# A change to a kernel

A Trainium2 kernel in raw Bass. Each change is traced through the code before it is run; then its result is given, and at the end why.

## The inputs

From the reference program:

~~~python
kernel_name = 'mk_prb_d2_jaxref_r8_3b51f5'
~~~

The reference program's inputs, by name, type and shape:

~~~text
L0_attn_x: float32 [1, 2048, 128]
L0_attn_gamma: float32 [128]
L0_attn_w_q: float32 [128, 1024]
L0_attn_w_kv: float32 [128, 2048]
L0_attn_null_kv: float32 [16, 4, 64]
L0_attn_q_scale: float32 [64]
L0_attn_k_scale: float32 [64]
L0_attn_w_out: float32 [1024, 128]
L0_ffn_ln_g: float32 [128]
L0_ffn_ln_b: float32 [128]
L0_ffn_Wr: float32 [128, 7]
L0_ffn_W1: float32 [7, 128, 512]
L0_ffn_W3: float32 [7, 128, 512]
L0_ffn_W2: float32 [7, 512, 128]
L0_ffn_W1s: float32 [128, 512]
L0_ffn_W3s: float32 [128, 512]
L0_ffn_W2s: float32 [512, 128]
L1_attn_W_q: float32 [128, 128]
L1_attn_b_q: float32 [128]
L1_attn_W_k: float32 [128, 128]
L1_attn_b_k: float32 [128]
L1_attn_W_v: float32 [128, 128]
L1_attn_b_v: float32 [128]
L1_attn_W_o: float32 [128, 128]
L1_attn_b_o: float32 [128]
L1_ffn_Wg: float32 [128, 8]
L1_ffn_W1: float32 [8, 128, 512]
L1_ffn_b1: float32 [8, 512]
L1_ffn_W2: float32 [8, 512, 128]
L1_ffn_b2: float32 [8, 128]
~~~

## The kernel

This version passes the check below. Parts that the changes do not touch are left out, as marked.

~~~python
from contextlib import ExitStack
from dataclasses import dataclass
import numpy as np
import concourse.bass as bass
from concourse import mybir
ALU = mybir.AluOpType
ACT = mybir.ActivationFunctionType
F32 = mybir.dt.float32
F16 = mybir.dt.float16
BF16 = mybir.dt.bfloat16
U32 = mybir.dt.uint32
I32 = mybir.dt.int32
AX_X = mybir.AxisListType.X
P = 128
D = 128
T = 2048
NT = T // P
QW = 512
NQB = T // QW
TPQ = QW // P
EPS = 1e-5
BIG = 1e30
E = 8
F = 512
FC = F // P
CAP0 = 366
CAP1 = 2 * 2 * T // E
ROUTED = (E - 1, E)
BLOCK_W = (CAP0, QW)
BLOCKS_PER = (1, CAP1 // QW)
SLOTS = (ROUTED[0] * CAP0, ROUTED[1] * CAP1)
# ... lines 32 to 36 left out
NULLS = 2
KW = NULLS + T
ROW_ONE = 64
ROW_POS = 96
ALIBI_REF = QW // 2
H1 = 16
# ... lines 43 to 49 stand in the diff
    count = [0]
    def link(ins):
        count[0] += 1
        ins.then_inc(sem, 1)
        eng.wait_ge(sem, count[0])
    return link
CHUNKS = [(qt, c, QW * c, min(QW * (c + 1), P * (qt + 1))) for qt in range(NT) for c in range(qt // TPQ + 1)]
NCH = len(CHUNKS)
# ... lines 58 to 63 left out
def spread_weighed(items, costs, first, last, room):
    out = [[] for _ in room]
    total, have = sum(costs), sum(room[first:last + 1])
    slot, used, limit = first, 0, room[first]
# ... lines 68 to 76 left out
def layer_norm(link, dve, src, dst, cen, sq, col, last, var_ready, rstd_ready, turn):
    wide = [P, NT, D]
# ... lines 79 to 86 left out
def pick_top(link, dve, logits, best, eq, cand, first, mask, expert_less):
    wide = [P, NT, E]
# ... lines 89 to 95 left out
def prepare(nc, mem, layer, dram):
    routed = E - 1 if layer == 0 else E
    capacity = CAP0 if layer == 0 else CAP1
    with ExitStack() as ctx:
        def sb(name, shape, dt=F32):
            return ctx.enter_context(nc.sbuf_tensor(f"{name}_{layer}", shape, dt))
        def sem(name):
            return ctx.enter_context(nc.semaphore(f"{name}_{layer}"))
# ... lines 104 to 119 left out
        before = sb("before", [P, 2 * NT, E])
# ... lines 121 to 125 left out
        turned = [ctx.enter_context(nc.psum_tensor(f"turned{n}_{layer}", [P, QW], F32)) for n in range(NQB)]
# ... lines 127 to 131 left out
        step = sem("step")
# ... lines 133 to 167 left out
        def _(sp):
# ... lines 169 to 183 left out
            if layer == 0:
# ... lines 185 to 190 left out
                for n in range(2):
                    rows = mem.expert_in[n][0:SLOTS[n], :].rearrange("r d -> (r d)").rearrange("(p a) -> p a", p=P)
# ... lines 193 to 204 left out
        def _(dve):
# ... lines 206 to 227 left out
            if layer == 0:
# ... lines 229 to 235 left out
                ks = mem.scales[0:DH0, 1:2]
# ... lines 237 to 239 left out
                for dst, src in ((mem.null_hi, nk_hi), (mem.null_lo, nk_lo)):
                    view = src[:, :].rearrange("d (p a n) -> d p a n", a=2, n=NULLS)
# ... lines 242 to 293 left out
            keep, slot = keep_slot[:, 0, :], keep_slot[:, 1, :]
# ... lines 295 to 383 left out
def combine(dve, mem, layer, back, gathered, combined, part=0, parts=1):
# ... lines 385 to 392 left out
def experts(nc, mem, layer, dram, beside=None):
    with ExitStack() as ctx:
        def sb(name, shape, dt=F32):
            return ctx.enter_context(nc.sbuf_tensor(f"f_{name}_{layer}", shape, dt))
        def sem(name):
            return ctx.enter_context(nc.semaphore(f"f_{name}_{layer}"))
        def banks(name, n):
            return [ctx.enter_context(nc.psum_tensor(f"f_{name}{k}_{layer}", [P, QW], F32)) for k in range(n)]
        gated = layer == 0
        routed, width, per = ROUTED[layer], BLOCK_W[layer], BLOCKS_PER[layer]
        tiles = [(at, min(P, width - at)) for at in range(0, width, P)]
        shared = NQB if gated else 0
        step_blocks = 2 * per
# ... lines 406 to 413 left out
        rows = [sb(f"rows{k}", [P, TPQ, D]) for k in range(2)]
# ... lines 415 to 421 left out
        loaded = [sem("loaded0"), mem.shared_loaded if gated else sem("loaded1")]
        rows_loaded = [sem(f"rows_loaded{k}") for k in range(2)]
        turned = sem("turned")
# ... lines 425 to 430 left out
        stored = [sem(f"stored{k}") for k in range(2)]
        block = ctx.enter_context(nc.Block())
        per_load = 16 * 3
        whole, odd = divmod(width, P)
        row_dmas = 16 * (2 if odd else 1)
        d_w1 = dram["w1_0" if gated else "w1_1"]
        d_w2 = dram["w2_0" if gated else "w2_1"]
        in_rows = mem.expert_in[layer][0:SLOTS[layer], :].rearrange("(g r) d -> g r d", r=width)
# ... lines 439 to 452 stand in the diff
            flat_block = dram_block.rearrange("o r d -> (o r) d")
            yield sb_rows[:, 0:whole, :], flat_block[0:P * whole, :].rearrange("(c p) d -> p c d", p=P)
            if odd:
                yield sb_rows[0:odd, whole, :], flat_block[P * whole:width, :]
        @block.sync
        def _(sp):
            def load(k, e):
                sp.dma_start(w1[k][:, :], flat(d_w1[bass.ds(e, 1), :, :])).then_inc(loaded[k], 16)
                sp.dma_start(w2[k][:, :, :].rearrange("p c d -> p (c d)"), flat(d_w2[bass.ds(e, 1), :, :])).then_inc(loaded[k], 16)
                if gated:
                    sp.dma_start(w3[k][:, :], flat(dram["w3_0"][bass.ds(e, 1), :, :])).then_inc(loaded[k], 16)
                else:
                    sp.dma_start(b1[k][:, :], flat(dram["b1_1"][bass.ds(e, 1), :, :])).then_inc(loaded[k], 16)
# ... lines 466 to 468 left out
            def store_rows(n, g):
                sp.wait_ge(y_read, g + (shared + 1 + 2))
                for here, there in pieces(result[n % 2], out_rows[bass.ds(g, 1), :, :]):
                    sp.dma_start(there, here).then_inc(stored[n % 2], 16)
            def step(i, blocks):
                for n in range(blocks):
                    g = i * step_blocks + n
                    if is_block(g + 2):
                        sp.wait_ge(turned, g + 1)
# ... lines 478 to 513 left out
        def _(pe):
            def turn_rows(i, n):
# ... lines 516 to 519 left out
                mm.then_inc(turned, 1)
# ... lines 521 to 528 left out
            def down(k, b, where, ready, free, after_tile=None):
                pe.wait_ge(hidden_ready, ready)
                pe.wait_ge(y_read, free)
                for at, count in where:
                    for f in range(FC):
                        mm = pe.matmul(ps_y[b][0:count, at:at + D], hidden[:, b, f, at:at + count],
                                       w2[k][:, f, :], start=(f == 0), stop=(f == FC - 1))
                    if after_tile:
                        after_tile()
# ... lines 538 to 547 stand in the diff
                    src = x_t[n % 2][:, 0:width]
                    if n % per == 0:
                        pe.wait_ge(loaded[k], (i + (k if gated else 0)) * per_load + per_load)
                    pe.wait_ge(x_ready, g + 1)
                    for f in range(FC):
                        up(k, src, width, f, g * FC + (shared * FC + f - 1) if n > 0 or f >= 2 else None)
                        if f == 0 and is_block(g + 1):
                            turn_rows(*((i, n + 1) if n + 1 < step_blocks else (i + 1, 0)))
# ... lines 556 to 560 left out
            if gated:
                pe.wait_ge(loaded[1], per_load)
# ... lines 563 to 573 left out
        def _(act):
# ... lines 575 to 583 left out
            def step(i, blocks):
                for n in range(blocks):
                    g = i * step_blocks + n
                    k = n // per
                    if not gated and n % per == 0:
                        act.wait_ge(loaded[k], i * per_load + per_load)
# ... lines 590 to 597 left out
        def _(dve):
# ... lines 599 to 602 left out
            def turn_x(g, b):
                dve.wait_ge(turned, g + 1)
                if gated:
                    dve.tensor_scalar(x_t[b][:, 0:width], ps_x[b][:, 0:width], mem.vecs[:, 1:2], mem.vecs[:, 2:3],
                                      ALU.mult, ALU.add).then_inc(x_ready, 1)
                else:
                    dve.tensor_copy(x_t[b][:, 0:width], ps_x[b][:, 0:width]).then_inc(x_ready, 1)
            def take(b, done, before):
                dve.wait_ge(down_done, done)
                dve.wait_ge(stored[b], before)
                for here, there in ([(result[b][:, 0:whole, :], ps_y[b][:, 0:P * whole])] +
                                    ([(result[b][0:odd, whole:whole + 1, :], ps_y[b][0:odd, P * whole:P * whole + D])] if odd else [])):
                    ins = dve.tensor_copy(here.rearrange("p c d -> p (c d)"), there)
                ins.then_inc(y_read, 1)
            def add_shared(q):
                dve.wait_ge(down_done, q + 1)
# ... lines 619 to 628 stand in the diff
                        if f == 1 and is_block(g + 1):
                            turn_x(g + 1, (n + 1) % 2)
                        if gated:
                            gate_unit(n % 2, width, f, g * FC + (shared * FC + f + 1))
                        along(1 if f != 1 or n == 0 else 1 + TPQ)
                        if f == FC - 1 and n > 0:
                            take((n - 1) % 2, g + shared, i * (per * row_dmas) + ((n - 1) // 2 + 1) * row_dmas)
                along(TPQ)
                take((blocks - 1) % 2, g + (shared + 1), i * (per * row_dmas) + ((blocks - 1) // 2 + 1) * row_dmas)
            if beside:
                beside.clear(dve)
            dve.memset(result[0][:, 0, 0:1], 0.0).then_inc(y_read, 2)
            dve.memset(result[0][:, 0, 1:2], 0.0).then_inc(stored[0], row_dmas)
            dve.memset(result[1][:, 0, 0:1], 0.0).then_inc(stored[1], row_dmas)
# ... lines 643 to 659 left out
WINDOW = 32
WPC = QW // WINDOW
NW = NULLS + T // WINDOW
TAB_W = KT0 + NQB * NW
NPROB = 4
# ... lines 665 to 699 left out
class Ring0:
    def __init__(self, last=None):
        self.at, self.counts = 0, [0, 0]
        self.last = list(last or [None] * RING0)
    def put(self, kind, what, acts=False):
        bank = self.at % RING0
        unit = Unit(kind, what, self.at, sum(self.counts), acts, self.counts[acts], self.last[bank])
# ... lines 707 to 715 left out
def mask_half(mem, a, h, start, stop):
    rows = slice(P // 2 * a, P // 2 * a + P // 2)
# ... lines 718 to 722 left out
def mask_queries(pe, mem, blocks):
    for h in range(2):
        lo, last = P // 2 * h, []
# ... lines 726 to 743 left out
    for qb in range(NQB - 1):
# ... lines 745 to 811 left out
    for _, _, _, one, two in slots0(first, last)[0]:
        for unit in one + two:
# ... lines 814 to 817 left out
def attention0(nc, mem, dram):
    with ExitStack() as ctx:
        def sb(name, shape, dt=F32):
            return ctx.enter_context(nc.sbuf_tensor(f"a0_{name}", shape, dt))
        def sem(name):
            return ctx.enter_context(nc.semaphore(f"a0_{name}"))
# ... lines 824 to 850 left out
        neg_max = sb("neg_max", [P, 2 * TPQ], F16)
        max_row = [sb(f"max_row{k}", [2 * TPQ, P], F16) for k in range(2)]
        back = [mem.y, mem.hT[:, :].rearrange("p (t d) -> p t d", d=D)]
        ps_st = [ctx.enter_context(nc.psum_tensor(f"a0_st{k}", [P, 2, QW], F32)) for k in range(2)]
# ... lines 855 to 858 left out
        zeroed = sem("zeroed")
# ... lines 860 to 863 left out
        ring_full = sem("ring_full")
# ... lines 865 to 877 left out
        neg_step = sem("neg_step")
        neg_ready = sem("neg_ready")
# ... lines 880 to 886 left out
        def bank_of(unit):
            return ring[unit.at % RING0]
# ... lines 889 to 1122 left out
        def _(act):
# ... lines 1124 to 1128 left out
            def take(unit, base, count=0):
# ... lines 1130 to 1145 left out
                elif kind == "trans":
                    x, k, g = what
                    dst, at = ((q_hi, 0), (k_hi, NULLS))[k]
# ... lines 1149 to 1155 left out
            def step(i, first=False, last=False):
                base = base0(i)
                for n, x, s, one, two in slots0(first, last)[0]:
# ... lines 1159 to 1162 left out
                    if x < 2:
                        qb, kb = SLOTS0[s]
                        c0, r = first_col0(qb, kb), kb - TPQ * qb
# ... lines 1166 to 1197 left out
        def _(pool):
            def add(i, n, x, s, first, last):
                qb, kb = SLOTS0[s]
                r, c0 = kb - TPQ * qb, first_col0(qb, kb)
# ... lines 1202 to 1207 left out
                if kb == 1:
                    if qb >= 2 or x == 1 or not first:
                        pool.wait_ge(pv_done, slots - s + ENDS0[(qb + 2) % NQB] + 1 - (NS0 if qb < 2 else 0))
                    before = prob[:, (s - 1) % NPROB, :, :]
# ... lines 1212 to 1220 left out
            def step(i, first=False, last=False):
# ... lines 1222 to 1248 left out
        def _(dve):
            def take(unit, base, pair, i):
                kind, what, bank = unit.kind, unit.what, bank_of(unit)
# ... lines 1252 to 1256 left out
                elif kind == "max":
                    x, a, c = what
                    qt, n, lo, hi = CHUNKS[c]
                    at, count = NULLS + WPC * n, (hi - lo) // WINDOW
# ... lines 1261 to 1278 left out
            def negate(x, qb, pair, done):
                dve.wait_ge(done_v, done)
                count = NULLS + WPC * (qb + 1)
# ... lines 1282 to 1285 left out
                dve.reduce_max(neg_max[:, :], level[:, :, :, 0:count].rearrange("p a j n -> p (a j) n"), AX_X,
                               negate=True).then_inc(neg_ready, 1)
            def sums(pair, g):
                dve.wait_ge(sq_done, pair * NQB + g + 1)
                view = sq[:, g % 2, :, :].rearrange("p t (g d) -> p (t g) d", d=DH0)
                dve.reduce_sum(ssq[:, 4 * TPQ * g:4 * TPQ * (g + 1)], view, AX_X).then_inc(ss_done, 1)
            def inverse_roots(pair):
                done = 0
                def link(ins):
                    nonlocal done
                    done += 1
                    ins.then_inc(newton_step, 1)
                    dve.wait_ge(newton_step, pair * NEWTON_STEPS + done)
                dve.wait_ge(ss_done, pair * NQB + NQB)
                half, square = newton[:, 0, :], newton[:, 1, :]
# ... lines 1301 to 1309 left out
            def normalise(pair, g):
                rows = raw[:, TPQ * g:TPQ * g + TPQ, :].rearrange("p t (g d) -> p t g d", d=DH0)
# ... lines 1312 to 1320 left out
            def step(i, first=False, last=False):
# ... lines 1322 to 1374 left out
EARLY1 = [c for c in range(NCH) if CHUNKS[c][0] < NT - TPQ]
NEG_AT1 = {len(LATE1) - 1: (0, LAST_QB)}
for qb1 in range(LAST_QB):
    NEG_AT1[len(LATE1) + max(n for n, c in enumerate(EARLY1) if CHUNKS[c][0] // TPQ == qb1)] = (1, qb1)
TURN_AT1 = {(s1 + 1) % NS1: (ahead1 if s1 + 1 < NS1 else ahead1 - 1, qb1) for s1, (ahead1, qb1) in NEG_AT1.items()}
TURNS_BEFORE1 = LAST_QB
# ... lines 1381 to 1391 stand in the diff
    n: int
    g: int
    s: int
    chunk: tuple
    others: list
def slots1():
    at, out = TURNS_BEFORE1, []
    for n in range(ALL1 + TAIL1):
        g, s = divmod(n, NS1)
# ... lines 1401 to 1411 left out
        for qb, end in enumerate(ENDS1):
            for kind, after in (("out", OUT_AFTER1), ("trans", TRANS_AFTER1), ("proj", PROJ_AFTER1)):
                whose, where = divmod(n - end - after, NS1)
                if where == 0 and 0 <= whose < GROUPS and (kind == "out" or whose == GROUPS - 1):
                    others.append((kind, (whose, qb), at))
                    at += 1
        out.append(Slot1(n, g, s, chunk, others))
    for kind in ("trans", "proj"):
        if not any(o[0] == kind and o[1][1] == LAST_QB for slot in out for o in slot.others):
# ... lines 1421 to 1427 stand in the diff
        def sem(name):
            return ctx.enter_context(nc.semaphore(f"p1_{name}"))
        w, bias, rope = mem.w_qkv1, mem.b_qkv1, mem.rope
        raw = sb("raw", [P, NT, 3 * P])
        a_cos = sb("a_cos", [P, NT, 64])
# ... lines 1433 to 1449 stand in the diff
        block = ctx.enter_context(nc.Block())
        @block.sync
        def _(sp):
            for r in range(1, 4):
# ... lines 1454 to 1463 stand in the diff
            for t in range(NT):
                if t >= 2:
# ... lines 1466 to 1497 stand in the diff
            dve.wait_ge(raw_ready, NT)
# ... lines 1499 to 1555 stand in the diff
    table, rows = mem.turned_tables[(h - a) % HPG1], slice(32 * a, 32 * a + 32)
    return table[rows, 0:P], table[rows, lo:hi]
def max_heads1(pe, mem, own, x, c, heads, banks, full, done, free):
    qt, _, lo, hi = CHUNKS[c]
    diag = hi == P * (qt + 1)
# ... lines 1561 to 1567 stand in the diff
    if diag:
        for h in range(4):
            for a, bank in zip(heads, banks):
                select, mask = quarter(mem, a, h, P + 32 * h, 2 * P)
                mm = pe.matmul(bank[:, hi - lo - P + 32 * h:hi - lo], select, mask, start=False, stop=h == 3)
                if h == 3:
                    mm.then_inc(full, 1)
def max_reduce1(dve, own, a, c, bank, full, wanted, done):
    qt, n, lo, hi = CHUNKS[c]
# ... lines 1577 to 1612 stand in the diff
        def sem(name):
            return ctx.enter_context(nc.semaphore(f"a1_{name}"))
        qs, ks, maxima = own.qs, own.ks, own.maxima
        prob = sb("prob", [P, 2, HPG1, QW])
        sums = sb("sums", [P, 2, QW])
        heads = sb("heads", [P, NT, H1 * FOLD1])
# ... lines 1619 to 1627 stand in the diff
        ring = own.ps_mx + [ctx.enter_context(nc.psum_tensor("a1_mx2", [P, QW], F32))]
        gathered = sem("gathered")
        combined = sem("combined")
        loaded = own.loaded
        st_full = sem("st_full")
# ... lines 1633 to 1639 stand in the diff
        row_loaded = [sem(f"row_loaded{qb}") for qb in range(NQB)]
        fin_step = sem("fin_step")
        norm_ready = sem("norm_ready")
        stored = sem("stored")
        block = ctx.enter_context(nc.Block())
        def bank_of(at):
            return ring[at % RING1]
        def first_col(s):
            qb, kt = SLOTS1[s]
            return max(P * (kt - TPQ * qb), 0)
        def nth_block(g, qb):
            return NQB * g + qb
        @block.sync
        def _(sp):
            def turn_row(g, qb, done):
                sp.wait_ge(ring_done, done)
                for a in range(HPG1):
                    sp.dma_start(qs[g % 2][32 * a:32 * a + 1, QW * qb:QW * qb + QW].rearrange("o (t p) -> o t p", p=P),
                                 max_row[qb % 2][TPQ * a:TPQ * a + TPQ, :]).then_inc(row_loaded[qb], 16)
            for qb in range(TURNS_BEFORE1):
                turn_row(0, qb, qb + 1)
            for slot in slots1():
                for kind, (g, qb), at in slot.others:
                    if kind == "turn":
                        turn_row(g, qb, at + 1)
                    if kind == "proj":
                        sp.wait_ge(ring_done, at + 1)
                        sp.dma_start(out[QW * qb:QW * qb + QW, :].rearrange("(t p) d -> p t d", p=P),
# ... lines 1668 to 1674 stand in the diff
            gather(pool, mem, 1, back, gathered)
            weights = mem.weights[1][:, :].unsqueeze(2).to_broadcast([P, CHOICES, D])
            pool.tensor_tensor(back[:, :, :], back[:, :, :], weights, ALU.mult).then_inc(combined, 1)
            for k in range(2):
                pool.wait_ge(combined, k + 1)
                pool.tensor_tensor(mem.acc[:, :, :], mem.acc[:, :, :], back[:, NT * k:NT * k + NT, :],
                                   ALU.add).then_inc(combined, 1)
        @block.tensor
        def _(pe):
            turned_at = {}
            def wait_bank(at):
                if at >= RING1:
                    pe.wait_ge(ring_done, at - RING1 + 1)
# ... lines 1688 to 1695 stand in the diff
                max_heads1(pe, mem, own, g % 2, c, MAX_ORDER1[2 * half:2 * half + 2], [bank_of(p) for p in places],
                           ring_full, ring_done, [p - RING1 + 1 if p >= RING1 else None for p in places])
            def scores(g, s, half):
                (qb, kt), c0 = SLOTS1[s], first_col(s)
# ... lines 1700 to 1707 stand in the diff
                        select, mask = quarter(mem, a, h, 3 * P, 3 * P + wide)
                        mm = pe.matmul(ps_st[half][:, a % 2, c0:c0 + wide], select, mask, start=False, stop=h == 3)
                mm.then_inc(st_full, 1)
            def weighted(m):
                g, s = divmod(m, NS1)
                (qb, kt), c0 = SLOTS1[s], first_col(s)
                pe.wait_ge(exp_done, 2 * m + 2)
                if kt == 0 and m > 0:
                    pe.wait_ge(ot_read, nth_block(g, qb))
# ... lines 1717 to 1720 left out
            def unit(kind, g, qb, at):
                bank = bank_of(at)
# ... lines 1723 to 1726 left out
                if kind == "out":
                    pe.wait_ge(ot_read, nth_block(g, qb) + 1)
# ... lines 1729 to 1745 left out
            for slot in slots1():
# ... lines 1747 to 1752 left out
                if n < ALL1:
                    if s == 0:
                        pe.wait_ge(loaded[g % 2], 16 * GROUP_LOADS * (g // 2 + 1))
                    if SLOTS1[s][1] == 0:
                        pe.wait_ge(row_loaded[SLOTS1[s][0]], 16 * HPG1 * (g + 1))
                    for half in range(2):
                        if n >= 1:
                            pe.wait_ge(exp_done, 2 * n - 1 + half)
# ... lines 1761 to 1768 left out
        def _(act):
# ... lines 1770 to 1772 left out
            for n in range(ALL1):
                (qb, kt), c0 = SLOTS1[n % NS1], first_col(n % NS1)
                for half in range(2):
                    act.wait_ge(st_full, 2 * n + half + 1)
                    if half == 0 and n >= 2:
                        act.wait_ge(pv_done, n - 1)
                    act.activation(prob[:, n % 2, 2 * half:2 * half + 2, c0:QW], ps_st[half][:, :, c0:QW], ACT.Exp,
                                   scale=SCALE1).then_inc(exp_done, 1)
                if kt == 0 and n > 0:
                    take_out(n, (qb - 1) % NQB)
            take_out(ALL1, LAST_QB)
        @block.vector
        def _(dve):
# ... lines 1786 to 1800 stand in the diff
                view = heads[:, tiles, :].rearrange("p t (h f) -> p t h f", f=FOLD1)
                dve.reciprocal(rden[:, :, :], view[:, :, :, DH1]).then_inc(fin_step, 1)
                dve.wait_ge(fin_step, qb + 1)
                dve.tensor_tensor(normed[:, :, :].rearrange("p t (h f) -> p t h f", f=DH1), view[:, :, :, 0:DH1],
                                  rden[:, :, :].unsqueeze(3).to_broadcast([P, TPQ, H1, DH1]), ALU.mult).then_inc(norm_ready, 1)
            def unit(kind, g, qb, at):
# ... lines 1807 to 1809 left out
                bank = bank_of(at)
                dve.wait_ge(ring_full, at + 1)
                if kind == "out":
                    wide = HPG1 * FOLD1
                    dve.tensor_copy(heads[:, TPQ * qb:TPQ * qb + TPQ, wide * g:wide * g + wide],
                                    bank[:, 0:wide * TPQ].rearrange("p (j f) -> p j f", j=TPQ)).then_inc(ring_done, 1)
                    if g == GROUPS - 1:
                        normalise(qb, at + 1)
                elif kind == "trans":
                    dve.tensor_copy(normed_t[:, :], bank[:, :]).then_inc(ring_done, 1)
                elif kind == "proj":
# ... lines 1821 to 1823 left out
                    dve.tensor_tensor(acc, acc, bank[:, :], ALU.add).then_inc(ring_done, 1)
# ... lines 1825 to 1837 left out
def build(nc, dram, out, phases="0af1AFs"):
    mem = Memory()
    with ExitStack() as ctx:
        def sb(name, shape, dt=F32):
            return ctx.enter_context(nc.sbuf_tensor(name, shape, dt))
        mem.acc = sb("acc", [P, NT, D])
        mem.y = sb("y", [P, NT, D])
        mem.hT = sb("hT", [P, T])
        mem.yaT = sb("yaT", [P, KW])
        mem.vecs = sb("vecs", [P, 3])
        mem.slot_to = [sb(f"slot_to{n}", [P, CHOICES], U32) for n in range(2)]
        mem.slot_from = [sb(f"slot_from{n}", [P, CHOICES], U32) for n in range(2)]
        mem.weights = [sb(f"weights{n}", [P, CHOICES]) for n in range(2)]
        mem.expert_in = [nc.dram_tensor(f"expert_in{n}", (SLOTS[n] + 2 * T, D), F32).ap() for n in range(2)]
        mem.expert_out = [nc.dram_tensor(f"expert_out{n}", (SLOTS[n], D), F32).ap() for n in range(2)]
        mem.ident = sb("ident_f", [P, P])
        mem.tables = sb("tables", [P, 4 * P], BF16)
        mem.ident_b, mem.mask_qb, mem.mask_kb = mem.tables[:, 0:P], mem.tables[:, P:2 * P], mem.tables[:, 2 * P:4 * P]
        mem.ident_h = sb("ident_h", [P, P], F16)
        mem.mask_q = sb("mask_qf", [P, P])
        mem.mask_k = sb("mask_kf", [P, 2 * P])
        mem.swapped = sb("swapped", [P, 4 * P], BF16)
        mem.lower = sb("lower_f", [P, P])
        mem.lower_b = sb("lower_b", [P, P], BF16)
        mem.ones_b = sb("ones_b", [P, P], BF16)
        mem.minus_half = sb("minus_half", [P, 4 * NT])
        mem.scales = sb("scales_s", [P, 2])
        mem.null_hi = sb("null_hi", [P, PAIRS, NULLS], F16)
        mem.null_lo = sb("null_lo", [P, PAIRS, NULLS], F16)
        mem.w_qkv = sb("w_qkv", [P, 3 * P])
        mem.w_loaded = ctx.enter_context(nc.semaphore("w_loaded"))
        with ExitStack() as early:
            mem.shared = {n: early.enter_context(nc.sbuf_tensor(f"shared_{n}", shape, F32))
                          for n, shape in (("w1", [P, F]), ("w3", [P, F]), ("w2", [P, FC, D]))}
            mem.shared_loaded = early.enter_context(nc.semaphore("shared_loaded"))
# ... lines 1873 to 1878 left out
        mem.w_qkv1 = sb("w_qkv1", [P, 3 * P])
        mem.b_qkv1 = sb("b_qkv1", [P, 3 * P])
        mem.rope = sb("rope", [P, 2, NT, 64])
        mem.turned_tables = [mem.tables] + [sb(f"turned_tables{r}", [P, 4 * P], BF16) for r in range(1, 4)]
        mem.values_all = sb("values_all", [P, GROUPS, NT, HPG1, 32])
# ... lines 1884 to 1890 left out
def constants():
# ... lines 1892 to 1904 left out
    blocks = np.arange(-(TPQ * (NQB - 1)), TPQ + 1)
# ... lines 1906 to 1922 left out
def laid_out(v):
# ... lines 1924 to 1946 left out
    def turned(m):
# ... lines 1948 to 1953 left out
def kernel(**inputs):
# ... lines 1955 to 1957 left out
    arrays, dram = {}, {}
    every = laid_out({k: np.asarray(a) for k, a in inputs.items()}) | constants()
    for name, a in every.items():
        a = np.ascontiguousarray(a)
        arrays[f"in_{name}"] = a
        dram[name] = nc.dram_tensor(f"in_{name}", a.shape, mybir.dt.from_np(a.dtype), kind="ExternalInput").ap()
# ... lines 1964 to 1967 left out
~~~

## The check

Each version is built for the chip and then run in the instruction-level simulator with its race detector on. The run must end, and the outputs must be finite and agree with the reference within bounds. A version can fail by a data race, a semaphore race, a deadlock, NaN or inf, wrong values, a read of memory that it has not written, or a refusal by the build. The simulator fills memory that was never written with NaN and refuses most reads of bytes that still belong to an earlier tile.

## Change 1, to the kernel above

~~~diff
--- before.py
+++ after.py
@@ -43,7 +43,6 @@
 DH1 = 8
 HPG1 = 4
 GROUPS = H1 // HPG1
-PARTS = 2
 def flat(ap):
     return ap.rearrange("o a b -> (o a) b")
 def chain(eng, sem):
@@ -439,14 +438,20 @@
         out_rows = mem.expert_out[layer].rearrange("(g r) d -> g r d", r=width)
         all_blocks = routed * per
         final = (routed + 1) // 2 - 1
+        begun = final - (1 if beside else 0)
+        units = 2 * FC * step_blocks * (final - begun + 1)
         def run(eng, step):
-            loops = (routed - 2) // 2
+            loops = min((routed - 2) // 2, begun)
             with eng.Fori(0, loops) as i:
                 step(i, step_blocks)
             for i in range(loops, (routed + 1) // 2):
                 step(i, min(step_blocks, all_blocks - i * step_blocks))
         def is_final(i):
             return isinstance(i, int) and i == final
+        def is_along(i):
+            return beside and isinstance(i, int) and i >= begun
+        def places_of(i, blocks):
+            return iter(range(2 * FC * step_blocks * (i - begun), 2 * FC * (step_blocks * (i - begun) + blocks)))
         def is_block(g):
             return not isinstance(g, int) or g < all_blocks
         def pieces(sb_rows, dram_block):
@@ -538,10 +543,10 @@
                 mm.then_inc(down_done, 1)
             def step(i, blocks):
                 after = None
-                if beside and is_final(i):
-                    places = iter(range(2 * FC * blocks))
+                if is_along(i):
+                    places = places_of(i, blocks)
                     def after():
-                        beside.tensor(pe, mem, next(places), 2 * FC * blocks)
+                        beside.tensor(pe, mem, next(places), units)
                 for n in range(blocks):
                     g = i * step_blocks + n
                     k = n // per
@@ -619,10 +624,10 @@
                 acc = mem.acc[:, TPQ * q:TPQ * q + TPQ, :].rearrange("p t d -> p (t d)")
                 dve.tensor_tensor(acc, ps_y[q % 2][:, :], acc, ALU.add).then_inc(y_read, 1)
             def step(i, blocks):
-                places = iter(range(2 * FC * blocks))
+                places = places_of(i, blocks) if is_along(i) else None
                 def along(count):
-                    for _ in range(count if beside and is_final(i) else 0):
-                        beside.vector(dve, next(places), 2 * FC * blocks)
+                    for _ in range(count if places else 0):
+                        beside.vector(dve, next(places), units)
                 for n in range(blocks):
                     g = i * step_blocks + n
                     for f in range(FC):
@@ -1381,11 +1386,10 @@
 OUT_AFTER1, TRANS_AFTER1, PROJ_AFTER1, TAIL1 = 3, 5, 7, 6
 RING1 = 3
 MAX_ORDER1 = (2, 3, 0, 1)
-ROWS1 = 1 + 3 * DH1
+ROWS1 = 1 + DH1
 FOLD1 = DH1 + 1
-HEAD_LOADS1 = 5
+HEAD_LOADS1 = 4
 GROUP_LOADS = HPG1 * HEAD_LOADS1
-SHIFT_UNIT1 = 64.0
 SCALE1 = float(1 / np.sqrt(np.float32(DH1)))
 @dataclass
 class Slot1:
@@ -1421,7 +1425,7 @@
             out[-1].others.append((kind, (GROUPS - 1, LAST_QB), at))
             at += 1
     return out
-def project1(nc, mem, dram, parts, values_all):
+def project1(nc, mem, dram, parts, parts_b, values_all):
     with ExitStack() as ctx:
         def sb(name, shape, dt=F32):
             return ctx.enter_context(nc.sbuf_tensor(f"p1_{name}", shape, dt))
@@ -1433,17 +1437,18 @@
         b_sin = sb("b_sin", [P, NT, 64])
         a_sin = sb("a_sin", [P, NT, 64])
         b_cos = sb("b_cos", [P, NT, 64])
-        turned = sb("turned", [P, NT, P])
-        part = sb("part", [P, 2, PARTS, NT, P], F16)
-        part_t = sb("part_t", [P, 2 * PARTS, T], F16)
+        turned = sb("turned", [P, 2, NT, P])
+        part_t = sb("part_t", [P, 2, T])
+        part_b = sb("part_b", [P, 2, T], BF16)
         ps = [ctx.enter_context(nc.psum_tensor(f"p1_ps{k}", [P, QW], F32)) for k in range(2)]
-        ps_t = [ctx.enter_context(nc.psum_tensor(f"p1_pt{k}", [P, 2 * QW], F16)) for k in range(4)]
+        ps_t = [ctx.enter_context(nc.psum_tensor(f"p1_pt{k}", [P, QW], F32)) for k in range(6)]
         projected = sem("projected")
         step = sem("step")
         raw_ready = sem("raw_ready")
-        parts_ready = sem("parts_ready")
+        halves = sem("halves")
         turned_full = sem("turned_full")
-        turned_read = sem("turned_read")
+        wide_read = sem("wide_read")
+        bf_read = sem("bf_read")
         stored = sem("stored")
         tables_loaded = sem("tables_loaded")
         scattered = sem("scattered")
@@ -1454,10 +1459,13 @@
                 cut = P - 32 * r
                 sp.dma_start(mem.turned_tables[r][0:cut, :], mem.tables[32 * r:P, :]).then_inc(tables_loaded, 16)
                 sp.dma_start(mem.turned_tables[r][cut:P, :], mem.tables[0:32 * r, :]).then_inc(tables_loaded, 16)
-            for n in range(2 * PARTS):
-                sp.wait_ge(turned_read, 2 * n + 2)
-                sp.dma_start(parts[n // PARTS, n % PARTS, :, :], part_t[:, n, :]).then_inc(stored, 16)
-            sp.wait_ge(stored, 16 * 2 * PARTS)
+            for k in range(2):
+                sp.wait_ge(wide_read, NQB * k + NQB)
+                sp.dma_start(parts[k, :, :], part_t[:, k, :]).then_inc(stored, 16)
+            for k in range(2):
+                sp.wait_ge(bf_read, NQB * k + NQB)
+                sp.dma_start(parts_b[k, :, :], part_b[:, k, :]).then_inc(stored, 16)
+            sp.wait_ge(stored, 16 * 4)
             sp.wait_ge(tables_loaded, 16 * 6)
         @block.tensor
         def _(pe):
@@ -1466,32 +1474,31 @@
                     pe.wait_ge(raw_ready, t - 1)
                 pe.matmul(ps[t % 2][:, 0:3 * P], mem.hT[:, P * t:P * t + P], w[:, :], start=True, stop=True)\
                   .then_inc(projected, 1)
-            for n in range(2 * PARTS):
-                pe.wait_ge(parts_ready, n + 1)
-                for half in range(2):
-                    u = 2 * n + half
-                    if u >= 4:
-                        pe.wait_ge(turned_read, u - 3)
-                    for j in range(NT // 2):
-                        mm = pe.transpose(ps_t[u % 4][:, P * j:P * j + P],
-                                          part[:, n // PARTS, n % PARTS, NT // 2 * half + j, :], mem.ident_h[:, :])
-                    mm.then_inc(turned_full, 1)
+            for u in range(2 * NQB):
+                k, qb = divmod(u, NQB)
+                if qb == 0:
+                    pe.wait_ge(halves, 2 * k + 2)
+                if u >= 6:
+                    pe.wait_ge(wide_read, u - 5)
+                    pe.wait_ge(bf_read, u - 5)
+                for j in range(TPQ):
+                    mm = pe.transpose(ps_t[u % 6][:, P * j:P * j + P], turned[:, k, TPQ * qb + j, :], mem.ident[:, :])
+                mm.then_inc(turned_full, 1)
         @block.scalar
         def _(act):
             act.wait_ge(raw_ready, NT)
             for a in range(HPG1):
                 v = raw[:, :, 2 * P:3 * P].rearrange("p t (g a d) -> p g t a d", a=HPG1, d=DH1)
                 act.copy(values_all[:, :, :, a, 0:DH1], v[:, :, :, a, :])
-            for u in range(4 * PARTS):
-                n, half = divmod(u, 2)
+            for u in range(2 * NQB):
+                k, qb = divmod(u, NQB)
                 act.wait_ge(turned_full, u + 1)
-                act.copy(part_t[:, n, 2 * QW * half:2 * QW * (half + 1)], ps_t[u % 4][:, :]).then_inc(turned_read, 1)
+                act.copy(part_t[:, k, QW * qb:QW * qb + QW], ps_t[u % 6][:, :]).then_inc(wide_read, 1)
         @block.gpsimd
         def _(pool):
             scatter(pool, mem, 1, scattered)
         @block.vector
         def _(dve):
-            link = chain(dve, step)
             for t in range(NT):
                 dve.wait_ge(projected, t + 1)
                 dve.tensor_tensor(raw[:, t, :], ps[t % 2][:, 0:3 * P], bias[:, :], ALU.add).then_inc(raw_ready, 1)
@@ -1499,57 +1506,56 @@
             cos, sin = rope[:, 0, :, :], rope[:, 1, :, :]
             for k in range(2):
                 even, odd = raw[:, :, P * k:P * k + 64], raw[:, :, P * k + 64:P * k + P]
-                link(dve.tensor_tensor(a_cos[:, :, :], even, cos, ALU.mult))
-                link(dve.tensor_tensor(b_sin[:, :, :], odd, sin, ALU.mult))
-                link(dve.tensor_tensor(a_sin[:, :, :], even, sin, ALU.mult))
-                link(dve.tensor_tensor(b_cos[:, :, :], odd, cos, ALU.mult))
-                view = turned[:, :, :].rearrange("p t (h c f) -> p t h c f", h=H1, c=2)
+                dve.tensor_tensor(a_cos[:, :, :], even, cos, ALU.mult).then_inc(step, 1)
+                dve.tensor_tensor(b_sin[:, :, :], odd, sin, ALU.mult).then_inc(step, 1)
+                dve.tensor_tensor(a_sin[:, :, :], even, sin, ALU.mult).then_inc(step, 1)
+                dve.tensor_tensor(b_cos[:, :, :], odd, cos, ALU.mult).then_inc(step, 1)
+                dve.wait_ge(step, 4 * k + 4)
+                view = turned[:, k, :, :].rearrange("p t (h c f) -> p t h c f", h=H1, c=2)
                 def by_head(m):
                     return m[:, :, :].rearrange("p t (h f) -> p t h f", h=H1)
-                link(dve.tensor_tensor(view[:, :, :, 0, :], by_head(a_cos), by_head(b_sin), ALU.subtract))
-                link(dve.tensor_tensor(view[:, :, :, 1, :], by_head(a_sin), by_head(b_cos), ALU.add))
-                dve.tensor_copy(part[:, k, 0, :, :], turned[:, :, :]).then_inc(parts_ready, 1)
-                dve.wait_ge(parts_ready, PARTS * k + 1)
-                dve.tensor_tensor(part[:, k, 1, :, :], turned[:, :, :], part[:, k, 0, :, :], ALU.subtract).then_inc(parts_ready, 1)
-                dve.wait_ge(parts_ready, PARTS * k + 2)
+                dve.tensor_tensor(view[:, :, :, 0, :], by_head(a_cos), by_head(b_sin), ALU.subtract).then_inc(halves, 1)
+                dve.tensor_tensor(view[:, :, :, 1, :], by_head(a_sin), by_head(b_cos), ALU.add).then_inc(halves, 1)
+                dve.wait_ge(halves, 2 * k + 2)
+            for u in range(2 * NQB):
+                k, qb = divmod(u, NQB)
+                dve.wait_ge(turned_full, u + 1)
+                dve.tensor_copy(part_b[:, k, QW * qb:QW * qb + QW], ps_t[u % 6][:, :]).then_inc(bf_read, 1)
 def attention1(nc, mem, dram, out):
     with ExitStack() as outer:
-        parts = nc.dram_tensor("parts1", (2, PARTS, P, T), F16).ap()
+        parts = nc.dram_tensor("parts1", (2, P, T), F32).ap()
+        parts_b = nc.dram_tensor("parts_b1", (2, P, T), BF16).ap()
         values_all = mem.values_all
-        project1(nc, mem, dram, parts, values_all)
-        own = first_memory1(outer, nc)
-        experts(nc, mem, 1, dram, FirstMaxima(own, dram, parts))
-        attend1(nc, mem, dram, out, parts, values_all, own)
-def first_memory1(ctx, nc):
+        project1(nc, mem, dram, parts, parts_b, values_all)
+        own = first_memory1(outer, nc, parts, parts_b)
+        experts(nc, mem, 1, dram, FirstMaxima(own, dram))
+        attend1(nc, mem, dram, out, values_all, own)
+def first_memory1(ctx, nc, parts, parts_b):
     own = Memory()
-    own.qs, own.ks = [[ctx.enter_context(nc.sbuf_tensor(f"a1_{name}{x}", [P, T], F16)) for x in range(2)]
+    own.parts, own.parts_b = parts, parts_b
+    own.qs, own.ks = [[ctx.enter_context(nc.sbuf_tensor(f"a1_{name}{x}", [P, T], F32)) for x in range(2)]
                       for name in ("qs", "ks")]
-    own.zero_row = ctx.enter_context(nc.sbuf_tensor("a1_zero_row", [1, T], F16))
+    own.qb, own.kb = [[ctx.enter_context(nc.sbuf_tensor(f"a1_{name}{x}", [P, T], BF16)) for x in range(2)]
+                      for name in ("qb", "kb")]
     own.w_out = ctx.enter_context(nc.sbuf_tensor("a1_w_out", [P, D], F32))
     own.fold = ctx.enter_context(nc.sbuf_tensor("a1_fold", [P, HPG1 * FOLD1], F32))
     own.maxima = ctx.enter_context(nc.sbuf_tensor("a1_maxima", [P, NQB, HPG1, TPQ, NQB], F32))
     own.ps_mx = [ctx.enter_context(nc.psum_tensor(f"a1_mx{k}", [P, QW], F32)) for k in range(2)]
-    own.zeroed = [ctx.enter_context(nc.semaphore(f"a1_zeroed{x}")) for x in range(2)]
+    own.ones_set = [ctx.enter_context(nc.semaphore(f"a1_ones_set{x}")) for x in range(2)]
     own.loaded = [ctx.enter_context(nc.semaphore(f"a1_loaded{x}")) for x in range(2)]
     own.fixed_loaded = ctx.enter_context(nc.semaphore("a1_fixed_loaded"))
     own.mx_full = ctx.enter_context(nc.semaphore("a1_mx_full"))
     own.mx_done = ctx.enter_context(nc.semaphore("a1_mx_done"))
     return own
-def set_units1(eng, own, x):
-    twice = float(np.array([SHIFT_UNIT1] * 2, np.float16).view(np.float32)[0])
-    eng.memset(own.ks[x][:, :].bitcast(F32), twice).then_inc(own.zeroed[x], 1)
-def load_operands1(sp, own, parts, x, g):
+def set_ones1(eng, own, x):
+    eng.memset(own.ks[x][:, :], 1.0).then_inc(own.ones_set[x], 1)
+def load_operands1(sp, own, x, g):
     for a in range(HPG1):
         features = slice(DH1 * (HPG1 * g + a), DH1 * (HPG1 * g + a) + DH1)
-        at = 32 * a
-        sp.dma_start(own.qs[x][at:at + 1, :], own.zero_row[:, :]).then_inc(own.loaded[x], 16)
-        at += 1
-        sp.dma_start(own.qs[x][at:at + 2 * DH1, :],
-                     parts[0, 0:1, features, :].to_broadcast([2, DH1, T])).then_inc(own.loaded[x], 16)
-        sp.dma_start(own.ks[x][at:at + 2 * DH1, :], parts[1, 0:2, features, :]).then_inc(own.loaded[x], 16)
-        at += 2 * DH1
-        sp.dma_start(own.qs[x][at:at + DH1, :], parts[0, 1, features, :]).then_inc(own.loaded[x], 16)
-        sp.dma_start(own.ks[x][at:at + DH1, :], parts[1, 0, features, :]).then_inc(own.loaded[x], 16)
+        wide, narrow = slice(32 * a + 1, 32 * a + 1 + DH1), slice(32 * a, 32 * a + DH1)
+        for k, (dst, dst_b) in enumerate(((own.qs, own.qb), (own.ks, own.kb))):
+            sp.dma_start(dst_b[x][narrow, :], own.parts_b[k, features, :]).then_inc(own.loaded[x], 16)
+            sp.dma_start(dst[x][wide, :], own.parts[k, features, :]).then_inc(own.loaded[x], 16)
 def rows_of(a):
     return slice(32 * a, 32 * a + ROWS1)
 def quarter(mem, a, h, lo, hi):
@@ -1561,7 +1567,8 @@
     for a, bank, before in zip(heads, banks, free):
         if before is not None:
             pe.wait_ge(done, before)
-        mm = pe.matmul(bank[:, 0:hi - lo], own.qs[x][rows_of(a), P * qt:P * qt + P], own.ks[x][rows_of(a), lo:hi],
+        rows = slice(32 * a, 32 * a + DH1)
+        mm = pe.matmul(bank[:, 0:hi - lo], own.qb[x][rows, P * qt:P * qt + P], own.kb[x][rows, lo:hi],
                        start=True, stop=not diag)
         if not diag:
             mm.then_inc(full, 1)
@@ -1577,36 +1584,36 @@
     dve.wait_ge(full, wanted)
     dve.reduce_max(own.maxima[:, qt // TPQ, a, qt % TPQ, n:n + 1], bank[:, 0:hi - lo], AX_X).then_inc(done, 1)
 class FirstMaxima:
-    def __init__(self, own, dram, parts):
-        self.own, self.dram, self.parts = own, dram, parts
+    def __init__(self, own, dram):
+        self.own, self.dram = own, dram
     def gpsimd(self, pool):
-        set_units1(pool, self.own, 1)
+        set_ones1(pool, self.own, 1)
     def clear(self, dve):
-        set_units1(dve, self.own, 0)
-        dve.memset(self.own.zero_row[:, :].bitcast(F32), 0.0).then_inc(self.own.zeroed[0], 1)
+        set_ones1(dve, self.own, 0)
     def sync(self, sp, x):
         if x == 0:
             sp.dma_start(self.own.fold[:, :], self.dram["fold"]).then_inc(self.own.fixed_loaded, 16)
             sp.dma_start(self.own.w_out[:, :], self.dram["w_out1"]).then_inc(self.own.fixed_loaded, 16)
-        sp.wait_ge(self.own.zeroed[x], 2 - x)
-        load_operands1(sp, self.own, self.parts, x, x)
+        sp.wait_ge(self.own.ones_set[x], 1)
+        load_operands1(sp, self.own, x, x)
     def pairs(self, unit, units):
-        return list(enumerate(EARLY1))[len(EARLY1) * unit // units:len(EARLY1) * (unit + 1) // units]
+        every = [(n, c, half) for n, c in enumerate(EARLY1) for half in range(2)]
+        return every[len(every) * unit // units:len(every) * (unit + 1) // units]
     def tensor(self, pe, mem, unit, units):
         own = self.own
         if unit == 0:
             pe.wait_ge(own.loaded[0], 16 * GROUP_LOADS)
-        for n, c in self.pairs(unit, units):
-            for a in range(0, HPG1, 2):
-                before = HPG1 * n + a
-                max_heads1(pe, mem, own, 0, c, (a, a + 1), own.ps_mx, own.mx_full, own.mx_done,
-                           (before - 1, before) if before > 0 else (None, None))
+        for n, c, half in self.pairs(unit, units):
+            a = 2 * half
+            before = HPG1 * n + a
+            max_heads1(pe, mem, own, 0, c, (a, a + 1), own.ps_mx, own.mx_full, own.mx_done,
+                       (before - 1, before) if before > 0 else (None, None))
     def vector(self, dve, unit, units):
         own = self.own
-        for n, c in self.pairs(unit, units):
-            for a in range(HPG1):
+        for n, c, half in self.pairs(unit, units):
+            for a in (2 * half, 2 * half + 1):
                 max_reduce1(dve, own, a, c, own.ps_mx[a % 2], own.mx_full, HPG1 * n + a + 1, own.mx_done)
-def attend1(nc, mem, dram, out, parts, values_all, own):
+def attend1(nc, mem, dram, out, values_all, own):
     with ExitStack() as ctx:
         def sb(name, shape, dt=F32):
             return ctx.enter_context(nc.sbuf_tensor(f"a1_{name}", shape, dt))
@@ -1619,9 +1626,8 @@
         rden = sb("rden", [P, TPQ, H1])
         normed = sb("normed", [P, TPQ, D])
         normed_t = sb("normed_t", [P, QW])
-        neg_wide = sb("neg_wide", [P, HPG1 * TPQ])
-        neg_max = sb("neg_max", [P, HPG1 * TPQ], F16)
-        max_row = [sb(f"max_row{k}", [HPG1 * TPQ, P], F16) for k in range(2)]
+        neg_max = sb("neg_max", [P, HPG1 * TPQ])
+        max_row = [sb(f"max_row{k}", [HPG1 * TPQ, P]) for k in range(2)]
         back = sb("back", [P, CHOICES, D])
         ps_st = [ctx.enter_context(nc.psum_tensor(f"a1_st{k}", [P, 2, QW], F32)) for k in range(2)]
         ps_ot = ctx.enter_context(nc.psum_tensor("a1_ot", [P, QW], F32))
@@ -1633,7 +1639,6 @@
         exp_done = sem("exp_done")
         pv_done = sem("pv_done")
         ot_read = sem("ot_read")
-        neg_step = sem("neg_step")
         neg_ready = sem("neg_ready")
         ring_full = sem("ring_full")
         ring_done = sem("ring_done")
@@ -1668,7 +1673,7 @@
                                      mem.acc[:, TPQ * qb:TPQ * qb + TPQ, :]).then_inc(stored, 16)
                 if slot.s == 0 and 1 <= slot.g < GROUPS - 1:
                     sp.wait_ge(exp_done, 2 * NS1 * slot.g)
-                    load_operands1(sp, own, parts, (slot.g + 1) % 2, slot.g + 1)
+                    load_operands1(sp, own, (slot.g + 1) % 2, slot.g + 1)
             sp.wait_ge(stored, 16 * NQB)
         @block.gpsimd
         def _(pool):
@@ -1688,8 +1693,7 @@
             def turn(g, qb, at):
                 pe.wait_ge(neg_ready, nth_block(g, qb) + 1)
                 wait_bank(at)
-                pe.transpose(bank_of(at)[:, :].bitcast(F16)[0:HPG1 * TPQ, 0:P], neg_max[:, :],
-                             mem.ident_h[:, :]).then_inc(ring_full, 1)
+                pe.transpose(bank_of(at)[0:HPG1 * TPQ, 0:P], neg_max[:, :], mem.ident[:, :]).then_inc(ring_full, 1)
             def maxima_of(chunk, half):
                 g, c, at = chunk
                 places = range(at + 2 * half, at + 2 * half + 2)
@@ -1700,8 +1704,8 @@
                 diag = kt >= TPQ * qb
                 two = (2 * half, 2 * half + 1)
                 for a in two:
-                    mm = pe.matmul(ps_st[half][:, a % 2, c0:QW], ks[g % 2][rows_of(a), P * kt:P * kt + P],
-                                   qs[g % 2][rows_of(a), QW * qb + c0:QW * qb + QW], start=True, stop=not diag)
+                    mm = pe.matmul(ps_st[half][:, a % 2, :], ks[g % 2][rows_of(a), P * kt:P * kt + P],
+                                   qs[g % 2][rows_of(a), QW * qb:QW * qb + QW], start=True, stop=not diag)
                 for h in range(4 if diag else 0):
                     for a in two:
                         wide = 32 * h + 32
@@ -1786,15 +1790,13 @@
             def negate(g, qb, done_sem, all_done):
                 dve.wait_ge(done_sem, all_done)
                 view = maxima[:, qb, :, :, 0:qb + 1].rearrange("p a j c -> p (a j) c")
-                dve.reduce_max(neg_wide[:, :], view, AX_X, negate=True).then_inc(neg_step, 1)
-                dve.wait_ge(neg_step, nth_block(g, qb) + 1)
-                dve.tensor_scalar(neg_max[:, :], neg_wide[:, :], 1.0 / SHIFT_UNIT1, None, ALU.mult).then_inc(neg_ready, 1)
+                dve.reduce_max(neg_max[:, :], view, AX_X, negate=True).then_inc(neg_ready, 1)
             def turn(g, qb, at):
                 dve.wait_ge(ring_full, at + 1)
                 two_ago = nth_block(g, qb) - 2
                 if two_ago >= 0:
                     dve.wait_ge(row_loaded[two_ago % NQB], 16 * HPG1 * (two_ago // NQB + 1))
-                dve.tensor_copy(max_row[qb % 2][:, :], bank_of(at)[:, :].bitcast(F16)[0:HPG1 * TPQ, 0:P]).then_inc(ring_done, 1)
+                dve.tensor_copy(max_row[qb % 2][:, :], bank_of(at)[0:HPG1 * TPQ, 0:P]).then_inc(ring_done, 1)
             def normalise(qb, taken):
                 dve.wait_ge(ring_done, taken)
                 tiles = slice(TPQ * qb, TPQ * qb + TPQ)
~~~

### Trace

1. Hunks in order.
- `PARTS` is dropped.
- `experts` gains `begun`, `units`, `is_along` and `places_of`, and `loops` is capped.
- PE and DVE steps take places across two steps.
- `ROWS1` becomes 9, `HEAD_LOADS1` 4, and `SHIFT_UNIT1` goes.
- `project1` gets `turned` [P,2,NT,P], `part_t` F32, `part_b` BF16, six F32 banks `ps_t`, and semaphores `halves`, `wide_read`, `bf_read`.
- `parts1` becomes F32, and `parts_b1` is new.
- `first_memory1` gets F32 `qs`/`ks`, BF16 `qb`/`kb` and `ones_set`.
- Load, maxima and `FirstMaxima` follow this layout.
- `attend1` has F32 `neg_max` and `max_row`, an F32 turn, and scores that write all 512 columns.

2. Do the places in `experts` run out? For layer 1, `per` = 1024//512 = 2, `step_blocks` = 4, `all_blocks` = 16 and `final` = 9//2-1 = 3. `begun` = 2, `units` = 2*4*4*2 = 64 and `loops` = min(3,2) = 2. Steps 2 and 3 are unrolled with 4 blocks each. `places_of(2,4)` gives 0..31 and `places_of(3,4)` gives 32..63. DVE consumes 4 at n=0, then 1+5+1+1 = 8 at each of n=1..3, then `along(4)`: 32 per step. PE consumes one per down tile (16). The rest are called in lines 556-560 and nearby, which are left out; the old range was also 32 for four blocks. For layer 0, with no `beside`, `begun` = 3 and `loops` = min(2,3) = 2, as before.

3. Can step 2 hang on `pe.wait_ge(own.loaded[0], 16 * GROUP_LOADS)`? PE now meets this one step earlier. `beside.sync` is called from left-out SP lines, so its place cannot be read. If it sat inside SP's final step, SP would first need `y_read` from step 2 and a cycle would form. `clear(dve)` stands before the first step, so its producer is early. This stays an unseen risk.

4. Pairs: `EARLY1` holds 4*1+4*2+4*3 = 24 chunks, so `every` has 48 entries over 64 units. Unit 0 takes [0:0], unit 1 takes [0:1], unit 63 takes [47:48]. For n=0, half=1, `before` = 2, so the waits are `mx_done` 1 and 2. Bank 0 was last read as reduction 1 and bank 1 as reduction 2, which is exact. DVE wants 4n+a+1, so 3 and 4. The last count is 96. PE's half 1 now waits on an entry that DVE takes in an earlier unit rather than the same one, which is a looser dependence. `turn_x(g + 1, ...)` at the step boundary has the same form as between blocks. Both sides walk the same list.

5. `project1` DVE chain. At k=0 four products raise `step` to 4 and `dve.wait_ge(step, 4 * k + 4)` guards their reads. Two writes raise `halves` to 2 and the wait follows before k=1 overwrites `a_cos`. At k=1 the values are 8 and 4. Only DVE increments either semaphore. PE waits for `halves` 2 at u=0 and 4 at u=4, so it reads complete `turned[:, k]`.

6. Transposes have F32 input, F32 `mem.ident` and F32 PSUM output, which is legal. A unit is 4*128 columns, one bank. Banks: `ps` 2 + `ps_t` 6 = 8, exactly full. Unit 6 reuses bank 0 after `wide_read` >= 1 and `bf_read` >= 1; unit 7 after 2 and 2. Both readers are covered.

7. Do the readers conflict with each other? ACT waits `turned_full` u+1 and copies `ps_t[u % 6]`; DVE waits on the same value and copies the same bank. Nothing orders the two reads. The Trainium skill, in PSUM — Partial Sum Buffer, says ScalarE and VectorE reads of one bank and quadrant collide too, with an error and wrong data. For u=0..3, ACT can go while DVE is still in rope k=1. For u=4 and 5, DVE still has banks 0..3 to read, so ACT normally gets there first. Units 6 and 7 wait for DVE's first and second reads; ACT may take them while DVE is at 2..5. The order therefore rests on timing alone. On the chip this is a real hazard. As a memory race it is read against read, so no bytes depend on it; whether the check reports it depends on whether bank sharing by readers counts.

8. Stores: SP waits `wide_read` 4 and 8, then `bf_read` 4 and 8, and finally `stored` 64 = 16*4. DRAM `parts` and `parts_b` are complete before the block ends.

9. Are all operand rows written? The scores read rows 32a..32a+8. In `ks`, row 32a is 1.0 from `set_ones1` and the others come from the load, which waits for `ones_set[x]` >= 1 (one increment each: DVE for 0, Pool for 1). In `qs`, rows 32a+1..32a+8 come from the load and row 32a from `turn_row`, guarded by `row_loaded`. The maxima read `qb`/`kb` rows 32a..32a+7, written by the narrow load. `GROUP_LOADS` = 16 matches 4 DMAs for each of 4 heads. Group 2 reloads rows 1..8 only, so the ones survive.

10. Reload hazards: `load_operands1` for g+1 waits `exp_done` 2*NS1*g, which covers all scores of g-1. The maxima of g-1 precede its last scores on PE, and matmuls finish in program order. The new `qb`/`kb` buffers share that guard.

11. Wider scores: `ps_st[half][:, a % 2, :]` is one 2 KiB bank, and `exp` reads only c0:QW. The mask accumulates at c0:c0+wide where the first matmul has written. The `exp_done` guard is per half. All 512 `qs` columns of the block have been loaded by `row_loaded[qb]`. Neighbouring heads use different row tiles and different banks.

12. Turn: F32 `neg_max` [128,16] goes to bank[0:16,0:128], is copied to F32 `max_row`, and is sent to an F32 row with matching dtypes. `neg_step` and its wait went together with `neg_wide`. A maximum from bf16 products is only a shift shared by numerator and denominator, so its rounding cancels; the F32 scores are more exact than the old F16 parts.

13. Space: `project1` stays at 24576+16384+16384+16384+8192 = 81920 bytes. `own` grows by 28672 to about 50.8 KB. With about 88 KB persistent and 51.5 KB in `attend1`, the total is near 190 KB, against about 213 KB usable.

14. Weighing: the counts, rows and space close. The riskiest new access is the double read of `ps_t[u % 6]`; its overwrite is closed by `pe.wait_ge(bf_read, u - 5)` with its `wide_read` twin, while overlap of the two reads is closed by nothing. A bank-conflict report would be the first fault, with the unseen place of `beside.sync` behind it. The forecast leans to a pass, since two reads change no data.

Verdict before the run: it passes the check (chance of passing: 66 in 100).

### Result

The version failed with a data race.

~~~text
PsumBankConflict: PSUM bank conflict (core 0): DVE READ(p1_pt0) and the earlier Activation READ(p1_pt0) both use PSUM bank 2, partitions 0-31, and nothing orders them: the earlier instruction is Activation instruction #1025 and engine DVE is only synchronized with Activation instructions through #1020.
Prior Instruction I-14242 : ACT TensorCopy wait:S[p1_turned_full]>=1 out=[dt.float32@p1_part_t_set:[[4096, 128], [1, 512]]] in=[dt.float32@p1_pt0_set:[[512, 128], [1, 512]]]  update:S[p1_wide_read]++1
Current Instruction I-14408 : DVE TensorCopy wait:S[p1_turned_full]>=1 out=[dt.bfloat16@p1_part_b_set:[[4096, 128], [1, 512]]] in=[dt.float32@p1_pt0_set:[[512, 128], [1, 512]]]  update:S[p1_bf_read]++1
~~~

## Trying a fix

Step 7 found it: ACT I-14242 and DVE I-14408 both wait only for `p1_turned_full` at 1, then read `p1_pt0` in bank 2, partitions 0-31. DVE is synchronized with ACT through #1020, short of #1025. A repair must order DVE's read after ACT's for every unit.

~~~diff
--- before.py
+++ after.py
@@ -1521,4 +1521,5 @@
                 k, qb = divmod(u, NQB)
                 dve.wait_ge(turned_full, u + 1)
+                dve.wait_ge(wide_read, u + 1)
                 dve.tensor_copy(part_b[:, k, QW * qb:QW * qb + QW], ps_t[u % 6][:, :]).then_inc(bf_read, 1)
 def attention1(nc, mem, dram, out):
~~~

ACT's copy of unit u raises `wide_read` to u + 1, so each DVE copy follows ACT's read of that bank. For units 6 and 7, PE's `bf_read` wait orders DVE's old read before ACT's next one. ACT never waits for DVE inside a unit, so no cycle forms. No space is added. The left-out place of `beside.sync` in `experts` could still hide a deadlock, but a pass is more likely. Chance of passing: 81 in 100.

The patched version passed the check.

The run confirms that ordering DVE's copy after ACT's clears the conflict in all eight units, and that no other fault was hidden behind it in the simulator; the patched version was not run on a chip. The patch cures the fault. The try's "must order DVE's read after ACT's" is too strict: an order the other way, with each ACT copy waiting for `bf_read` at u + 1, would also keep the two reads apart; it was not run. The patch gives up DVE's freedom to copy a unit before ACT does, and the `turned_full` wait beside it is now implied. `ps_t` shows no further place to mend.

## Why change 1 failed

The deciding rule is in the Trainium skill's PSUM page: two different engines may not access one bank and quadrant at once, reads against reads included. A shared wait on PE's transposes orders each read after the write, and neither read after the other.

Before the change ACT alone read `ps_t`, so no second reader existed to order.

When two such reads overlap on a chip, the page reports `PSUM_COLLISION`, status 1004, and mostly wrong data in the colliding reads.

The trace in hindsight. Step 7 cited the right rule, then went wrong with "As a memory race it is read against read, so no bytes depend on it". The page it cited says that colliding readers mostly get wrong data, and the check reports PSUM bank conflicts. Step 14 repeated the error in "two reads change no data", after naming the bank conflict as the first fault, and forecast a pass. Step 7's estimate of who normally gets there first orders nothing either. The printed code sufficed: in the failing version no DVE wait in that loop names `wide_read`, and no ACT wait there names `bf_read`.

Step 3's suspected hang on `own.loaded[0]` is no fault in the simulator: the patched version keeps those lines and ends. The counts in step 4 recount correctly, as do the byte counts for `project1` and `own` in step 13.

To carry over. When a change gives a PSUM bank a reader on a second engine, look for a wait, or a chain of waits through another engine, that orders the two reads against each other in either direction; a shared wait on the producer is not one, and two reads of one bank and quadrant do conflict.
